# A change to a kernel

A Trainium2 kernel in raw Bass. Each change is traced through the code before it is run; then its result is given, and at the end why.

## The inputs

From the reference program:

~~~python
kernel_name = 'mk_gps_d1_gnn_r8_9db351'
~~~

The reference program's inputs, by name, type and shape:

~~~text
x: float32 [6250, 256]
src: int32 [200000]
dst: int32 [200000]
edge_weight: float32 [200000]
L0_mix_Wqkv: float32 [768, 256]
L0_mix_bqkv: float32 [768]
L0_mix_Wproj: float32 [256, 256]
L0_mix_bproj: float32 [256]
L0_mix_temperature: float32 [1, 8, 1, 1]
L0_ffn_gate_w: float32 [256, 8]
L0_ffn_gate_b: float32 [8]
L0_ffn_w1: float32 [8, 256, 1024]
L0_ffn_b1: float32 [8, 1024]
L0_ffn_w2: float32 [8, 1024, 256]
L0_ffn_b2: float32 [8, 256]
~~~

## The kernel

This version passes the check below. Parts that the changes do not touch are left out, as marked.

~~~python
import math
from contextlib import ExitStack, contextmanager
import concourse.bass as bass
from concourse import mybir
F32 = mybir.dt.float32
I32 = mybir.dt.int32
ALU = mybir.AluOpType
ACT = mybir.ActivationFunctionType
AX = mybir.AxisListType
P = 128
D = 256
SEG = 125
NPAR = 8
Z, QO, QL, FS, FO, CO, SO, D1 = range(NPAR)
LEVELS = 7
TWO_PI_A = 6.28125
TWO_PI_B = 0.0019350051879882812
TWO_PI_C = 2 * math.pi - TWO_PI_A - TWO_PI_B
ROUND = 12582912.0
PI_IN = 3.1415925
@contextmanager
def a_semaphore(nc, name):
    held = nc.alloc_semaphore(name)
    yield held
    nc.clear_and_free_semaphores([held])
class Writes:
    def __init__(self, nc, ctx, steps):
        self.L = steps // SEG
        self.W = 2 * self.L
        self.MOST = SEG * self.W // (4 * (P - 1)) + 1
        self.rows = nc.dram_tensor("write_rows", (SEG * self.W, WORDS), F32, kind="Internal").ap()
        self.nrun = ctx.enter_context(nc.sbuf_tensor("nrun", [1, 1], I32))
        self.ident = ctx.enter_context(nc.sbuf_tensor("ident", [P, P], F32))
        self.ones = ctx.enter_context(nc.sbuf_tensor("ones", [P, P], F32))
        self.base = ctx.enter_context(nc.sbuf_tensor("base", [P, SEG + 1], F32))
        self.moved = ctx.enter_context(nc.sbuf_tensor("moved", [P, SEG], F32))
def rotation_matrix(nc, ctx, wr, mT_out, zeroed):
    B = P - 1
    nrun, ident = wr.nrun, wr.ident
    FAR = float(1 << 22)
    def sem(n):
        return ctx.enter_context(a_semaphore(nc, n))
    with ExitStack() as c:
        def sb(n, s, t=F32):
            return c.enter_context(nc.sbuf_tensor(n, s, t))
        def ps(n):
            return c.enter_context(nc.psum_tensor(n, [P, 512], F32))
        X2 = range(2)
        number = sb("number", [P, 2]); past = sb("past", [P, 2]); inside = sb("inside", [P, 2]); begun = sb("begun", [P, 2, SEG]); shift = sb("shift", [P, 2])
        at = sb("at", [P, 2]); idx = sb("idx", [P, 2], I32); got = sb("got", [P, 2, WORDS])
        lane = [sb(f"lane{k}", [P, 1]) for k in range(2)]; ends = [sb(f"end{k}", [P, 1]) for k in range(2)]; alpha = sb("alpha", [P, 1]); beta = sb("beta", [P, 1])
# ... lines 52 to 62 stand in the diff
        HI = sb("HI", [P, 2, 5 * P])
        ST = [sb(f"ST{x}", [P, P]) for x in X2]
        own = [[sb(f"own{b}{x}", [P, D]) for x in X2] for b in X2]
        RR = [sb(f"R{x}", [P, D]) for x in X2]
# ... lines 67 to 76 stand in the diff
        s_zx = sem("zrow_kept"); s_wts = sem("wt_kept"); s_vs = sem("v_kept"); s_m = sem("m_updated"); s_keep = sem("keep_ready")
        s_setup = sem("n_ready"); s_dc = sem("loop_dve"); s_own = sem("own_rows"); s_R = sem("r_ready"); s_gc = sem("loop_pool")
        s_c = sem("loop_consts"); s_go = sem("pool_goes_on"); s_fin = sem("mt_in_psum"); s_mo = sem("mt_kept"); s_out = sem("mt_stored")
        mt = sb("mt", [P, 2, D])
        s_ln = sem("lane_consts"); s_en = sem("lane_ends"); s_dx = sem("index_chain"); s_ix = sem("rows_wanted"); s_got = [sem(f"rows_got{x}") for x in X2]; s_dd = sem("decode_chain"); s_par = sem("params_ready")
        INDEX, DECODE = 4, 3
        LAST = LEVELS - 1
        def power(x, k):
            if k == LAST:
                return None, HI[:, x, 4 * P:5 * P]
            t = QP[x][k % 2][:, :] if k < 4 else HI[:, x, (k - 4) * 2 * P:(k - 3) * 2 * P]
            return t[:, 0:P], t[:, P:2 * P]
        def gap(k):
            return 1 << k if k >= 4 else 0
        def turns(eng, body):
            cnt = eng.value_load(nrun[0:1, 0:1], min_val=1, max_val=wr.MOST)
            with eng.Fori(0, cnt) as j:
                for b in range(2):
                    body(j * 2 + b, b)
            return cnt * 2
        ROWS0 = 16
        zero = sb("zero", [P, ROWS0, zeroed.shape[1]]); s_zero = sem("zeros"); s_zeroed = sem("dram_zeroed")
        with nc.Block() as block:
            @block.gpsimd
            def _(g):
                for k in range(2):
                    g.iota(lane[k][:, :], pattern=[[0, 1]], base=k + 1, channel_multiplier=1, allow_small_or_imprecise_dtypes=True).then_inc(s_ln, 1)
                g.iota(number[:, :], pattern=[[B, 2]], base=-1, channel_multiplier=1, allow_small_or_imprecise_dtypes=True).then_inc(s_ln, 1)
                g.memset(got[:, :, :], 0.0).then_inc(s_ln, 1)
                g.iota(rowk[:, :], pattern=[[D, D]], base=0, channel_multiplier=0, allow_small_or_imprecise_dtypes=True).then_inc(s_c, 1)
                def fetched(turn):
                    g.wait_ge(s_ix, turn + 1); g.sem_inc(s_go, 1)
                    for x in X2:
                        g.indirect_dma_start(out=got[:, x, :], out_offset=None, in_=wr.rows, in_offset=bass.IndirectOffsetOnAxis(ap=idx[:, x:x + 1], axis=0),
                                             bounds_check=SEG * wr.W - 1, oob_is_err=False).then_inc(s_got[x], 16)
                g.wait_ge(s_ln, 4)
                fetched(0)
                g.memset(M[:, :, :], 0.0).then_inc(s_c, 1)
                g.wait_ge(s_c, 2)
                for k in range(2):
                    g.tensor_copy(M[:, k, k * P:(k + 1) * P], ident[:, :]).then_inc(s_c, 1)
                fetched(1)
                for x in X2:
                    g.memset(HI[:, x, :], 0.0).then_inc(s_c, 1)
                    g.memset(own[1][x][:, :], 0.0).then_inc(s_c, 1)
                    g.memset(V[1][x][:, D:D + 1], 0.0).then_inc(s_c, 1)
                g.memset(WT[:, :, :, :], 0.0).then_inc(s_c, 1)
                g.wait_ge(s_c, 11)
                g.engine_nop().then_inc(s_m, 1)
                g.engine_nop().then_inc(s_wts, 1)
                g.engine_nop().then_inc(s_R, 1)
                g.memset(zero[:, :, :], 0.0).then_inc(s_zero, 1)
                def body(i, b):
                    fetched(i + 2)
                    g.wait_ge(s_setup, i * 2 + 2); g.sem_inc(s_go, 1)
                    g.wait_ge(s_wts, i + 1); g.sem_inc(s_go, 1)
                    for x in X2:
                        g.tensor_scalar(r2[:, :], rowk[:, :], nxt[b][:, x, 1:2], nxt[b][:, x, 3:4], ALU.is_equal, ALU.mult).then_inc(s_gc, 1)
                        g.wait_ge(s_own, i * 2 + (x + 1)); g.sem_inc(s_go, 1)
                        g.tensor_scalar(r1[:, :], own[b][x][:, :], nxt[b][:, x, 4:5], None, ALU.mult).then_inc(s_gc, 1)
                        g.wait_ge(s_gc, i * 4 + (2 * x + 2)); g.sem_inc(s_go, 1)
                        g.tensor_tensor(RR[x][:, :], r1[:, :], r2[:, :], ALU.add).then_inc(s_R, 1)
                        g.wait_ge(s_R, i * 2 + (x + 2)); g.sem_inc(s_go, 1)
# ... lines 140 to 172 stand in the diff
                    z = gap(k + 1)
                    if k < LAST - 1:
                        put(pq[x][:, z:P], pk, qk[:, z:P])
                        put(pq[x][:, P:2 * P - z], qk, pk[:, 0:P - z]).then_inc(s_lv, 1)
                    elif k == LAST - 1:
                        put(pq[x][:, 0:P - z], qk, pk[:, 0:P - z]).then_inc(s_lv, 1)
                    if k:
                        pe.wait_ge(s_st, i * (2 * LEVELS) + (2 * (k - 1) + x + 1))
                        put(pst[x][:, gap(k):P], pk, ST[x][:, gap(k):P], start=False).then_inc(s_sp, 1)
                def chain_v(x, i, b):
                    pe.wait_ge(s_m, i * 2 + (x + 1))
                    pe.wait_ge(s_wts, i + 1)
                    pe.matmul(pv[:, 0:D], WT[:, x, 0, :], M[:, 0, :], start=True, stop=False)
                    pe.matmul(pv[:, 0:D], WT[:, x, 1, :], M[:, 1, :], start=False, stop=True).then_inc(s_v, 1)
# ... lines 187 to 193 stand in the diff
                for x in X2:
# ... lines 195 to 214 stand in the diff
                        pe.wait_ge(s_st, i * (2 * LEVELS) + (2 * LAST + x + 1))
                        pe.wait_ge(s_R, i * 2 + (x + 2))
                        for r in range(2):
                            last = pe.matmul(pw[:, x * D + r * P:x * D + (r + 1) * P], RR[x][:, r * P:(r + 1) * P], ST[x][:, :], start=True, stop=True)
                    last.then_inc(s_wt, 1)
                    for x in X2:
                        sum_begun(x, i + 1)
                done = turns(pe, body)
                for x in X2:
                    chain_v(x, done, 0)
                    chain_d(x, done, 0)
                pe.wait_ge(s_m, done * 2 + 3)
                for a in range(2):
                    for b in range(2):
                        last = pe.transpose(pd[a][:, b * P:(b + 1) * P], M[:, b, a * P:(a + 1) * P], ident[:, :])
                last.then_inc(s_fin, 1)
            @block.scalar
            def _(a):
# ... lines 233 to 240 stand in the diff
                def power_kept(x, i, k):
                    a.wait_ge(s_lv, i * (2 * LAST) + (2 * k + x + 1))
                    z = gap(k + 1)
                    if k == LAST - 1:
                        out, src = HI[:, x, 4 * P:5 * P - z], pq[x][:, 0:P - z]
                    elif k < 3:
                        out, src = QP[x][(k + 1) % 2][:, z:2 * P - z], pq[x][:, z:2 * P - z]
                    else:
                        out, src = HI[:, x, (k - 3) * 2 * P + z:(k - 2) * 2 * P - z], pq[x][:, z:2 * P - z]
                    a.activation(out, src, ACT.Copy).then_inc(s_p[x], 1)
                def sum_kept(x, i, k):
                    a.wait_ge(s_sp, i * (2 * LEVELS) + (2 * k + x + 1))
# ... lines 253 to 262 stand in the diff
                            if k < LAST:
                                power_kept(x, i, k)
# ... lines 265 to 275 stand in the diff
                    a.wait_ge(s_v, i * 2 + 2)
                    a.activation(WT[:, :, :, :].rearrange("p x a b -> p (x a b)"), pw[:, :], ACT.Copy).then_inc(s_wts, 1)
                done = turns(a, body)
                for x in X2:
# ... lines 280 to 312 stand in the diff
                    last.then_inc(s_m, 1)
                def indices(turn):
                    base = turn * INDEX
                    first = isinstance(turn, int) and turn == 0
                    if first:
                        v.tensor_scalar(past[:, :], number[:, :], 0.0, None, ALU.is_lt).then_inc(s_dx, 1)
                    else:
                        v.tensor_scalar(number[:, :], number[:, :], 2.0 * B, None, ALU.add).then_inc(s_dx, 1)
                    v.wait_ge(s_dx, base + 1)
                    for x in X2:
                        v.scalar_tensor_tensor(begun[:, x, :], wr.base[:, 0:SEG], number[:, x:x + 1], wr.moved[:, :], ALU.is_le, ALU.mult)
                    if first:
                        v.scalar_tensor_tensor(past[:, :], number[:, :], wr.base[:, SEG:SEG + 1], past[:, :], ALU.is_ge, ALU.add).then_inc(s_dx, 1)
                    else:
                        v.tensor_scalar(past[:, :], number[:, :], wr.base[:, SEG:SEG + 1], None, ALU.is_ge).then_inc(s_dx, 1)
                    v.wait_ge(s_dx, base + 2)
                    v.tensor_reduce(shift[:, :], begun[:, :, :], AX.X, ALU.max)
                    v.tensor_scalar(inside[:, :], past[:, :], -1.0, 1.0, ALU.mult, ALU.add).then_inc(s_dx, 1)
                    v.wait_ge(s_dx, base + 3)
                    v.scalar_tensor_tensor(at[:, :], past[:, :], FAR, shift[:, :], ALU.mult, ALU.add).then_inc(s_dx, 1)
                    v.wait_ge(s_dx, base + 4)
                    v.tensor_tensor(idx[:, :], at[:, :], number[:, :], ALU.add).then_inc(s_ix, 1)
                def decoded(turn, b):
                    base = turn * DECODE
                    p = par[b]
                    for x in X2:
                        v.wait_ge(s_got[x], turn * 16 + 16)
                    v.tensor_copy(p[:, :, FS:FO + 1], got[:, :, 0:2])
                    v.tensor_scalar(p[:, :, QL], got[:, :, 0], float(D - 1), None, ALU.add)
                    v.scalar_tensor_tensor(p[:, :, QO], got[:, :, 1], lane[0][:, 0:1], got[:, :, 2], ALU.add, ALU.subtract)
                    v.tensor_scalar(vl[:, :], got[:, :, 2], 0.25, beta[:, 0:1], ALU.is_equal, ALU.mult).then_inc(s_dd, 1)
                    v.wait_ge(s_dd, base + 1)
                    v.scalar_tensor_tensor(p[:, :, D1], vl[:, :], alpha[:, 0:1], inside[:, :], ALU.add, ALU.mult).then_inc(s_dd, 1)
                    v.wait_ge(s_dd, base + 2)
                    v.tensor_tensor(p[:, :, CO:SO + 1], got[:, :, 3:5], p[:, :, D1:D1 + 1].to_broadcast([P, 2, 2]), ALU.mult)
                    v.scalar_tensor_tensor(zt[:, :], got[:, :, 0], lane[1][:, 0:1], p[:, :, D1], ALU.add, ALU.mult).then_inc(s_dd, 1)
                    v.wait_ge(s_dd, base + 3)
                    v.tensor_scalar(p[:, :, Z], zt[:, :], -1.0, None, ALU.add).then_inc(s_par, 1)
                v.wait_ge(s_ln, 4)
                indices(0)
                for k in range(2):
                    v.tensor_scalar(ends[k][:, :], lane[0][:, :], (1.0, float(P))[k], None, ALU.is_equal).then_inc(s_en, 1)
                v.wait_ge(s_en, 2)
                v.tensor_scalar(alpha[:, :], ends[0][:, :], -1.0, 1.0, ALU.mult, ALU.add).then_inc(s_en, 1)
                v.tensor_tensor(beta[:, :], ends[0][:, :], ends[1][:, :], ALU.subtract).then_inc(s_en, 1)
                v.wait_ge(s_en, 4)
                decoded(0, 0)
# ... lines 360 to 381 stand in the diff
                v.wait_ge(s_fin, 1)
                for a in range(2):
                    v.tensor_copy(mt[:, a, :], pd[a][:, 0:D]).then_inc(s_mo, 1)
            @block.sync
            def _(sp):
                sp.wait_ge(s_zero, 1)
                whole, rest = divmod(zeroed.shape[0], P)
                for r in range(0, whole, ROWS0):
                    n = min(ROWS0, whole - r)
                    sp.dma_start(zeroed[r * P:(r + n) * P, :].rearrange("(p n) c -> p n c", n=n), zero[:, 0:n, :]).then_inc(s_zeroed, 16)
                sp.dma_start(zeroed[whole * P:, :], zero[0:rest, 0, :]).then_inc(s_zeroed, 16)
                sp.wait_ge(s_zeroed, 16 * (-(-whole // ROWS0) + 1))
                sp.wait_ge(s_mo, 2)
                sp.dma_start(mT_out.rearrange("(a p) c -> p a c", p=P), mt[:, :, :]).then_inc(s_out, 16)
                sp.wait_ge(s_out, 16)
def dram_rows(ap1d, parts, n, at=0):
    return bass.AP(tensor=ap1d.tensor, offset=at, ap=[[0, parts], [1, n]])
class Chain:
    def __init__(self, eng, sem, base=0):
        self.eng, self.sem, self.base, self.n = eng, sem, base, 0
    def link(self, ins):
        self.n += 1
        ins.then_inc(self.sem, 1)
        self.eng.wait_ge(self.sem, self.base + self.n)
def over_tiles(eng, first, body, last):
    with eng.Fori(0, (last - first) // 2) as h:
        for b in range(2):
            body(h * 2 + (first + b), (first + b) % 2, h)
T = 125
NT = 50
H = 8
DH = 32
E_N = 8
C = 256
QKV = 3 * C
MAIN = DH // 2 * DH
PR = MAIN + DH // 2
FEAT = PR + 1 + DH
TAIL = FEAT - MAIN
KW = MAIN + DH + DH // 2
VW = DH + 1
G5 = 5
SCALE = DH ** 0.25
EPS_N = 1e-12
NCK = 4
class AttentionWeights:
    def __init__(self, nc, ctx):
        def sb(n, s, t=F32):
            return ctx.enter_context(nc.sbuf_tensor("aw_" + n, s, t))
# ... lines 431 to 435 left out
        self.s_w = ctx.enter_context(a_semaphore(nc, "attention_weights"))
# ... lines 437 to 452 left out
def steps_and_moments(nc, wr, aw, src, dst, ew, x_dram, xT_dram, wqkvT, bqkv, start_loads):
    L, W = wr.L, wr.W
    nrun, ident, ones = wr.nrun, wr.ident, wr.ones
# ... lines 456 to 458 left out
    with ExitStack() as c:
        c.callback(nc.all_engine_barrier)
        def sb(n, s, t=F32):
            return c.enter_context(nc.sbuf_tensor("st_" + n, s, t))
        def sem(n):
            return c.enter_context(a_semaphore(nc, "st_" + n))
        def ps(n):
            return c.enter_context(nc.psum_tensor("st_ps_" + n, [P, 512], F32))
        ki = sb("ki", [SEG, W], I32); kf = sb("kf", [SEG, W]); own = sb("own", [SEG, W]); joins = sb("joins", [SEG, W]); scr = sb("scr", [SEG, W])
        big = sb("big", [SEG, 4 * W + 3 * L])
        slot, runs, vw, keep = (big[:, k * W:(k + 1) * W] for k in range(4))
        th, va, same = (big[:, 4 * W + k * L:4 * W + (k + 1) * L] for k in range(3))
# ... lines 471 to 494 left out
        S = [ps(f"s{h}") for h in range(HG)]
        p_p = [ps(f"p{g}") for g in range(2)]; p_m = ps("m"); p_xk = ps("xk")
# ... lines 497 to 507 left out
        with nc.Block() as block:
# ... lines 509 to 521 left out
            def _(g):
# ... lines 523 to 525 left out
                g.memset(ident[:, :], 0.0).then_inc(po, 1)
                g.memset(tri[:, :], 1.0).then_inc(po, 1)
                g.iota(starts[:, :], pattern=[[W, SEG]], base=0, channel_multiplier=0, allow_small_or_imprecise_dtypes=True).then_inc(po, 1)
                g.memset(eps[:, :], 1e-5).then_inc(s_c, 1)
                g.iota(row_i[:, :], pattern=[[0, 1]], base=0, channel_multiplier=1).then_inc(s_c, 1)
                g.iota(col_a[:, :], pattern=[[0, 4 * NCK], [1, DH]], base=0, channel_multiplier=0, allow_small_or_imprecise_dtypes=True).then_inc(s_c, 1)
                g.iota(col_i, pattern=[[1, 4 * NCK], [1, DH]], base=1, channel_multiplier=0).then_inc(s_c, 1)
                g.wait_ge(po, 6)
                g.affine_select(out=ident[:, :], in_=ident[:, :], compare_op=ALU.not_equal, fill=1.0,
                                base=0, pattern=[[-1, P]], channel_multiplier=1).then_inc(po, 1)
                g.affine_select(out=tri[:, :], in_=tri[:, :], compare_op=ALU.is_gt, fill=0.0,
                                base=0, pattern=[[1, SEG + 1]], channel_multiplier=-1).then_inc(tr, 1)
# ... lines 538 to 544 left out
                for s in range(FIRST, PAST):
                    if s == BASE_SLOT - 5:
                        g.wait_ge(ijfree, 1)
                        g.sem_inc(s_go, 1)
                        g.iota(slot, pattern=[[1, W]], base=1, channel_multiplier=0, allow_small_or_imprecise_dtypes=True).then_inc(sloti, 1)
# ... lines 550 to 559 left out
            def _(v):
# ... lines 561 to 573 left out
                def tile():
# ... lines 575 to 580 left out
                    if s == BASE_SLOT:
                        v.wait_ge(bs, 1)
                        v.tensor_copy(wr.base[:, :], p_xk[:, 0:SEG + 1])
                        v.tensor_tensor(wr.moved[:, :], starts[:, :], p_xk[:, 0:SEG], ALU.subtract).then_inc(based, 1)
                    t = s - 1
                    if 0 <= t < NT:
# ... lines 587 to 590 left out
                        v.tensor_tensor(kr[t % 3][:, :, 0:P].rearrange("p g (h d) -> p g h d", d=DH), kvs[t % 6][:, 0:C].rearrange("p (g h d) -> p g h d", g=2, d=DH),
                                        r[t % 2][:, :].rearrange("p (g h) -> p g h", g=2).unsqueeze(3).to_broadcast([T, 2, HG, DH]), ALU.mult).then_inc(v_kr, 1)
                    t = s
                    if 0 <= t < NT:
                        v.wait_ge(a_k2, t + 1)
                        tied(v.tensor_reduce(n2[:, :], heads(k2[t % 2][:, :]), AX.X, ALU.add))
# ... lines 597 to 621 left out
                v.tensor_scalar(col_a[:, :], col_a[:, :], row[:, 0:1], None, ALU.is_equal).then_inc(s_sc, 1)
                v.wait_ge(s_sc, 6)
                v.scalar_tensor_tensor(aw.pick[:, :, :].rearrange("p k c -> p (k c)"), col_b[:, :], row[:, 0:1], col_a[:, :], ALU.is_equal, ALU.add).then_inc(s_sc, 1)
# ... lines 625 to 640 left out
                v.tensor_scalar(va, fi, float(D), None, ALU.is_lt)
                link(v.tensor_scalar(vb, fj, float(D), None, ALU.is_lt))
                v.tensor_scalar(fi, fi, float(D - 1), None, ALU.min)
                link(v.tensor_scalar(fj, fj, float(D - 1), None, ALU.min))
                tile()
                link(v.tensor_tensor(same, fi, fj, ALU.is_equal))
                link(v.tensor_tensor(pr, same, vb, ALU.mult))
# ... lines 648 to 654 left out
                link(v.tensor_tensor(same, same, pr, ALU.add))
                tile()
                v.scalar_tensor_tensor(kf2[:, :, 0], fj, float(D), fi, ALU.mult, ALU.add)
                v.tensor_scalar(pr, pr, 65536.0, 131072.0, ALU.mult, ALU.add)
                link(v.scalar_tensor_tensor(vb, fi, float(D), fj, ALU.mult, ALU.add))
# ... lines 660 to 667 left out
                for o in range(2):
                    link(v.scalar_tensor_tensor(kf2[:, :, o], same, 0.5, kf2[:, :, o], ALU.mult, ALU.add))
                v.memset(joins[:, 0:1], 0.0)
                link(v.tensor_tensor(joins[:, 1:W], kf[:, 1:W], runs[:, 0:W - 1], ALU.is_equal))
# ... lines 672 to 675 left out
                link(v.tensor_tensor(own[:, :], own[:, :], vw, ALU.mult))
                tile()
                link(v.tensor_tensor(scr[:, :], joins[:, :], own[:, :], ALU.mult))
                v.tensor_tensor(keep, keep, scr[:, :], ALU.add)
                link(v.tensor_tensor(own[:, :], own[:, :], scr[:, :], ALU.subtract))
# ... lines 681 to 685 left out
                v.tensor_tensor_scan(scr[:, :], keep, own[:, :], 0.0, ALU.mult, ALU.add)
# ... lines 687 to 689 left out
                v.tensor_copy(own[:, :], scr[:, :])
                link(v.scalar_tensor_tensor(keep[:, 0:W - 1], runs[:, 0:W - 1], 0.0, vw[:, 1:W], ALU.is_ge, ALU.mult))
                v.wait_ge(po, 6)
                link(v.tensor_tensor_scan(vw, keep, zero1[:, 0:1].bitcast(F32).to_broadcast([SEG, W]), 0.0, ALU.add, ALU.add))
# ... lines 694 to 707 left out
                for b in range(BITS):
# ... lines 709 to 711 left out
                    link(v.scalar_tensor_tensor(then.bitcast(F32), bit, 0.0, now.bitcast(F32), ALU.is_equal, ALU.mult))
# ... lines 713 to 716 left out
                    v.copy_predicated(own[:, 0:W - s], bit[:, s:W], own[:, s:W])
# ... lines 718 to 722 left out
                v.tensor_scalar(free, last_key, D - 1, None, ALU.bitwise_and).then_inc(nums, 1)
                v.tensor_scalar(bit, last_key, 8, D - 1, ALU.logical_shift_right, ALU.bitwise_and).then_inc(nums, 1)
# ... lines 725 to 727 left out
                link(v.tensor_scalar(turns_f[:, :], wr.base[0:1, SEG:SEG + 1], 1.0 / (4 * (P - 1)), 0.499, ALU.mult, ALU.add))
# ... lines 729 to 755 left out
            def _(pe):
                def turned(s):
# ... lines 758 to 761 left out
                    if 0 <= s + 2 < NT:
                        pe.wait_ge(a_xn, s + 3)
                        for k in range(2):
                            last = pe.transpose(p_xk[:, k * T:(k + 1) * T], xn[(s + 2) % 3][:, k * P:(k + 1) * P], ident[0:T, 0:T])
                    if 0 <= s - 1 < NT:
                        pe.wait_ge(v_kr, s)
                        for g in range(2):
                            last = pe.transpose(p_xk[:, (2 + g) * T:(3 + g) * T], kr[(s - 1) % 3][:, g, 0:P], ident[0:T, 0:T])
# ... lines 770 to 829 left out
            def _(a):
                def turned_kept(s):
# ... lines 832 to 838 left out
                    a.activation(XK[s % 4][:, lo:hi, :], p_xk[:, lo * 2 * T:hi * 2 * T].rearrange("p (o c) -> p o c", c=2 * T), ACT.Copy).then_inc(a_xk, 1)
# ... lines 840 to 870 left out
                for s in range(FIRST, PAST):
                    if s == LAST_SLOT:
                        a.wait_ge(comp, 1)
                        a.activation(words[:, :, 3], own[:, :], ACT.Copy).then_inc(laid, 1)
                        a.activation(words[:, :, 4], joins[:, :], ACT.Copy).then_inc(laid, 1)
                        free = (kf[:, :].bitcast(I32), ki[:, :])[BITS % 2]
                        for k, field in enumerate((free, scr[:, :].bitcast(I32))):
                            a.wait_ge(nums, k + 1)
                            a.activation(words[:, :, k], field, ACT.Copy, scale=float(D)).then_inc(laid, 1)
                    tile(s)
                    if s == 1:
                        own2 = own[:, :].rearrange("p (l o) -> p l o", o=2)
# ... lines 883 to 886 left out
                    if s == 6:
# ... lines 888 to 890 left out
                        for o, sign in enumerate((-1.0, 1.0)):
                            a.activation(oth2[:, :, o], va, ACT.Copy, scale=sign).then_inc(sind, 1)
TW = 2 * T
NU = NT // 2
def attend(nc, aw, xT_dram, mT_dram, x_dram, x1, xn2, logits, x1_dram, out_dram):
    with ExitStack() as c:
        c.callback(nc.all_engine_barrier)
        def sb(n, s, t=F32):
            return c.enter_context(nc.sbuf_tensor("at_" + n, s, t))
        def sem(n):
            return c.enter_context(a_semaphore(nc, "at_" + n))
        def ps(n):
            return c.enter_context(nc.psum_tensor("at_ps_" + n, [P, 512], F32))
# ... lines 904 to 909 left out
        ident = sb("ident", [P, P]); BD = sb("BD", [P, P])
# ... lines 911 to 922 left out
        S = [ps(f"s{h}") for h in range(HG)]
        p_a = ps("a"); p_y = ps("y"); p_r = ps("r"); p_g = ps("g")
# ... lines 925 to 936 left out
        with nc.Block() as block:
# ... lines 938 to 952 left out
            def _(g):
                g.memset(ident[:, :], 0.0).then_inc(s_c, 1)
# ... lines 955 to 957 left out
                g.affine_select(out=ident[:, :], in_=ident[:, :], compare_op=ALU.not_equal, fill=1.0, base=0,
# ... lines 959 to 961 left out
                for u in range(NU):
                    g.wait_ge(s_x[u % 4], 32 * (u // 4) + 32)
                    g.sem_inc(s_go, 1)
                    g.tensor_tensor(xs[u % 4][:, :, :], xs[u % 4][:, :, :], bp[:, :].unsqueeze(1).to_broadcast([T, 2, C]), ALU.add).then_inc(s_xb, 1)
            @block.tensor
            def _(pe):
# ... lines 968 to 995 left out
                def y_begun(u):
# ... lines 997 to 999 left out
                    for w, m in ((DIAG, sq[u % 2]), (LIN, lin)):
                        for g in range(2):
                            pe.matmul(two(p_y)[:, g, :], w[:, g, :], m[:, g, :], start=(w is DIAG and g == 0), stop=False, skip_group_check=True)
# ... lines 1003 to 1022 left out
                def turned(u):
# ... lines 1024 to 1026 left out
                    for t in range(2):
                        for k in range(2):
                            at = (2 * t + k) * T
                            last = pe.transpose(p_g[:, at:at + T], xn2[:, 2 * u + t, k * P:(k + 1) * P], ident[0:T, 0:T])
# ... lines 1031 to 1039 left out
                for k in range(NCK):
                    last = pe.transpose(p_a[:, k * P:(k + 1) * P], pick[:, k, :], ident[:, :])
                last.then_inc(s_pt, 1)
                for g in range(2):
                    pe.wait_ge(s_es, g + 1)
                    for k in range(NCK):
                        at = DH + k * P
                        last = pe.transpose((p_y, p_r)[g][:, k * P:(k + 1) * P], E[:, g, at:at + P], ident[:, :])
                    last.then_inc(s_et, 1)
                pe.wait_ge(s_pn, 1)
                for g in range(2):
# ... lines 1051 to 1053 left out
                    pe.matmul(p_g[:, g * P:(g + 1) * P], Er[:, g, 0, :, :].rearrange("p a i -> p (a i)"), ident[:, :], start=False, stop=True)
                    last = pe.matmul(p_g[:, (2 + g) * P:(3 + g) * P], Er[:, g, 1, :, :].rearrange("p a i -> p (a i)"), ident[:, :], start=True, stop=True)
# ... lines 1056 to 1094 left out
            def _(a):
# ... lines 1096 to 1112 left out
                def xnT_of(u):
# ... lines 1114 to 1116 left out
                    a.activation(xnT[:, :, :, :].rearrange("p t k c -> p (t k c)"), p_g[:, 0:2 * TW], ACT.Copy).then_inc(a_xt, 1)
                a.wait_ge(s_pt, 1)
                a.activation(npick[:, :, :].rearrange("p k c -> p (k c)"), p_a[:, :], ACT.Copy, scale=-1.0).then_inc(s_pn, 1)
# ... lines 1120 to 1140 left out
            def _(v):
# ... lines 1142 to 1187 left out
                def logits_kept(u):
                    v.wait_ge(p_l, u + 1)
                    v.tensor_tensor(logits[:, 2 * u:2 * u + 2, :], p_g[0:T, 0:2 * E_N].rearrange("p (t e) -> p t e", e=E_N),
                                    gb[:, :].unsqueeze(1).to_broadcast([T, 2, E_N]), ALU.add).then_inc(v_l, 1)
# ... lines 1192 to 1205 left out
                for g in range(2):
                    v.tensor_scalar(Er[:, g, 0, :, :], E[:, g, 0:DH].unsqueeze(1).to_broadcast([P, 4, DH]), quad[:, g:g + 1], None, ALU.mult)
                    v.tensor_scalar(Er[:, g, 1, :, :], E[:, g, FEAT + DH // 2 - DH:].unsqueeze(1).to_broadcast([P, 4, DH]), lins[:, g:g + 1], None, ALU.mult)
# ... lines 1209 to 1251 left out
def route(nc, lg, xn, buf_dram):
    with ExitStack() as c:
        c.callback(nc.all_engine_barrier)
        def sb(n, s, t=F32):
            return c.enter_context(nc.sbuf_tensor("ro_" + n, s, t))
        def sem(n):
            return c.enter_context(a_semaphore(nc, "ro_" + n))
# ... lines 1259 to 1262 left out
        p_c = c.enter_context(nc.psum_tensor("ro_c", [P, 512], F32)); p_s = c.enter_context(nc.psum_tensor("ro_s", [P, 512], F32))
# ... lines 1264 to 1266 left out
        with nc.Block() as block:
# ... lines 1268 to 1279 left out
            def _(v):
# ... lines 1281 to 1283 left out
                def each(a):
                    return a[:, :].unsqueeze(2).to_broadcast([T, NT, E_N])
                ch.link(v.tensor_reduce(m[:, :], lg[:, :, :], AX.X, ALU.max))
                v.tensor_tensor(lg[:, :, :], lg[:, :, :], each(m), ALU.subtract).then_inc(s_e, 1)
                v.wait_ge(s_ex, 1)
                ch.link(v.tensor_reduce(m[:, :], lg[:, :, :], AX.X, ALU.add))
                ch.link(v.reciprocal(m[:, :], m[:, :]))
                ch.link(v.tensor_tensor(lg[:, :, :], lg[:, :, :], each(m), ALU.mult))
                ch.link(v.tensor_reduce(coef[:, :], lg[:, :, :], AX.X, ALU.max))
                ch.link(v.tensor_tensor(oh[:, :, :], lg[:, :, :], each(coef), ALU.is_equal))
                ch.link(v.tensor_tensor(lg[:, :, :], oh[:, :, :], w8[:, :, :], ALU.mult))
                ch.link(v.tensor_reduce(idx[:, :], lg[:, :, :], AX.X, ALU.max))
                v.tensor_tensor(oh[:, :, :], lg[:, :, :], each(idx), ALU.is_equal).then_inc(s_oh, 1)
# ... lines 1297 to 1305 left out
                ch.link(v.tensor_reduce(pos[:, :], ex[:, :, :], AX.X, ALU.add))
                v.tensor_scalar(idx[:, :], idx[:, :], -float(ROOM), float(E_N * ROOM), ALU.mult, ALU.add)
                ch.link(v.tensor_scalar(pos[:, :], pos[:, :], -1.0, None, ALU.add))
                ch.link(v.tensor_scalar(kept[:, :], pos[:, :], float(CAP), None, ALU.is_lt))
# ... lines 1310 to 1314 left out
            def _(g):
                g.iota(w8[:, :, :], pattern=[[0, NT], [-1, E_N]], base=E_N, channel_multiplier=0, allow_small_or_imprecise_dtypes=True).then_inc(s_c, 1)
# ... lines 1317 to 1320 left out
                g.affine_select(out=tri[:, :], in_=tri[:, :], compare_op=ALU.is_ge, fill=0.0, base=0,
                                pattern=[[1, T]], channel_multiplier=-1).then_inc(s_c, 1)
                g.iota(tok[:, :], pattern=[[T, NT]], base=1, channel_multiplier=1, allow_small_or_imprecise_dtypes=True).then_inc(s_c, 1)
# ... lines 1324 to 1329 left out
def experts(nc, buf_dram, w1, b1p, w2, b2, x1_dram, out_dram):
    with ExitStack() as c:
        c.callback(nc.all_engine_barrier)
        def sb(n, s, t=F32):
            return c.enter_context(nc.sbuf_tensor("ex_" + n, s, t))
        def sem(n):
            return c.enter_context(a_semaphore(nc, "ex_" + n))
        KC, FC, TT = C // P, HID // P, -(-ROOM // P)
# ... lines 1338 to 1340 left out
        ident = sb("ident", [P, P]); b1s = sb("b1", [P, E_N, FC]); b2s = sb("b2", [P, E_N, C])
# ... lines 1342 to 1347 left out
        p_x = [c.enter_context(nc.psum_tensor(f"ex_x{b}", [P, 512], F32)) for b in range(2)]
        p_h = [c.enter_context(nc.psum_tensor(f"ex_h{b}", [P, 512], F32)) for b in range(2)]
        p_y = [c.enter_context(nc.psum_tensor(f"ex_y{b}", [P, 512], F32)) for b in range(2)]
# ... lines 1351 to 1354 left out
        with nc.Block() as block:
# ... lines 1356 to 1370 left out
            def _(g):
                g.memset(ident[:, :], 0.0).then_inc(s_c, 1)
                g.wait_ge(s_c, 1)
                g.affine_select(out=ident[:, :], in_=ident[:, :], compare_op=ALU.not_equal, fill=1.0, base=0,
# ... lines 1375 to 1404 left out
            def _(pe):
                pe.wait_ge(s_c, 2)
                def turned(e, n):
# ... lines 1408 to 1412 left out
                    for j in range(4):
                        m = P if q * 4 + j < TT - 1 else LAST
                        last = pe.transpose(p_x[n % 2][:, j * P:j * P + m], xr[0:m, b, q * 4 + j, k * P:(k + 1) * P], ident[0:m, 0:m])
# ... lines 1416 to 1418 left out
                for e in range(E_N):
# ... lines 1420 to 1422 left out
                    for q, (lo, hi) in enumerate(halves):
# ... lines 1424 to 1443 left out
            def _(a):
                a.wait_ge(s_b, 32)
                def xT_kept(e, n):
                    k, (lo, hi) = n // 2, halves[n % 2]
                    a.wait_ge(s_xp, e * 4 + n + 1)
                    a.activation(XT[e % 2][:, k, lo:hi], p_x[n % 2][:, 0:hi - lo], ACT.Copy).then_inc(s_xk, 1)
                for n in range(4):
                    xT_kept(0, n)
                for e in range(E_N):
                    for q, (lo, hi) in enumerate(halves):
# ... lines 1454 to 1463 left out
            def _(v):
# ... lines 1465 to 1470 left out
                def tokens_of(e):
# ... lines 1472 to 1478 left out
                    v.tensor_scalar(none[:, :], xr[:, b, :, C], 0.0, float(NONE), ALU.is_equal, ALU.mult).then_inc(s_nn, 1)
                    v.wait_ge(s_nn, e + 1)
                    v.scalar_tensor_tensor(idx[b][:, :], xr[:, b, :, C], -1.0, none[:, :], ALU.add, ALU.add).then_inc(s_ix, 1)
                def finished(e, q):
# ... lines 1483 to 1485 left out
                    v.tensor_tensor(yo[:, :, :], yo[:, :, :], xr[:, b, js, C + 1:C + 2].to_broadcast([P, HB, C]), ALU.mult).then_inc(s_m, 1)
                    v.wait_ge(s_m, n + 1)
                    v.tensor_scalar(below[:, :, :], yo[:, :, :], F_MAX, None, ALU.is_le)
                    v.tensor_scalar(sign[:, :, :], yo[:, :, :], -F_MAX, None, ALU.is_lt).then_inc(s_f, 1)
# ... lines 1490 to 1512 left out
def gps_layer(nc, x, src, dst, edge_weight, wqkvT, bqkv, wprojT, bproj, temperature, gate_w, gate_b, w1, b1p, w2, b2, out):
# ... lines 1514 to 1517 left out
    with ExitStack() as keep:
# ... lines 1519 to 1526 left out
      with ExitStack() as c:
          def sb(n, s, t=F32):
              return c.enter_context(nc.sbuf_tensor(n, s, t))
# ... lines 1530 to 1557 left out
~~~

## The check

Each version is built for the chip and then run in the instruction-level simulator with its race detector on. The run must end, and the outputs must be finite and agree with the reference within bounds. A version can fail by a data race, a semaphore race, a deadlock, NaN or inf, wrong values, a read of memory that it has not written, or a refusal by the build. The simulator fills memory that was never written with NaN and refuses most reads of bytes that still belong to an earlier tile.

## Change 1, to the kernel above

~~~diff
--- before.py
+++ after.py
@@ -52,11 +52,11 @@
         vl = sb("vl", [P, 2]); zt = sb("zt", [P, 2])
         par = [sb(f"par{b}", [P, 2, NPAR]) for b in X2]
         nxt = [sb(f"nxt{b}", [P, 2, 5]) for b in X2]
-        zx = sb("zx", [P, 2, P])
-        q3 = sb("q3", [P, 3, P]); pred = [sb(f"pred{x}", [P, 3]) for x in X2]
-        e1 = sb("e1", [P, P]); e2 = sb("e2", [P, P])
+        zx = [sb(f"zx{b}", [P, 2, P]) for b in X2]
+        q3 = sb("q3", [P, 2, 3, P]); pred = sb("pred", [P, 2, 3]); same = sb("same", [P, 2]); lasts = sb("lasts", [P, 2])
+        e1 = sb("e1", [P, 2, P]); e2 = sb("e2", [P, 2, P])
         rowk = sb("rowk", [P, D])
-        NN = [[sb(f"N{b}{x}", [P, P]) for x in X2] for b in X2]
+        NB = [sb(f"N{b}", [P, 2, P]) for b in X2]; NN = [[t[:, x, :] for x in X2] for t in NB]
         NT = [sb(f"NT{x}", [P, P]) for x in X2]
         NI = [sb(f"NI{x}", [P, P]) for x in X2]
         QP = [[sb(f"QP{x}{h}", [P, 2 * P]) for h in range(2)] for x in X2]
@@ -67,10 +67,10 @@
         r1 = sb("r1", [P, D]); r2 = sb("r2", [P, D])
         WT = sb("WT", [P, 2, 2, P])
         M = sb("M", [P, 2, D]); kp = sb("kp", [P, 2])
-        V = [[sb(f"V{b}{x}", [P, D + 1]) for x in X2] for b in X2]
+        VB = [sb(f"V{b}", [P, 2, D + 1]) for b in X2]; V = [[t[:, x, :] for x in X2] for t in VB]
         pq = [ps(f"pq{x}") for x in X2]
         pst = [ps(f"pss{x}") for x in X2]
-        pv = ps("pv"); pd = [ps(f"pd{r}") for r in range(2)]; pw = ps("pw")
+        pv = ps("pv"); pdb = c.enter_context(nc.psum_tensor("pd", [P, 2, 512], F32)); pd = [pdb[:, r, :] for r in range(2)]; pw = ps("pw")
         s_nt = sem("nt_in_psum"); s_sp = sem("st_in_psum"); s_lv = sem("level_in_psum"); s_q = sem("nt_kept"); s_st = sem("st_kept")
         s_p = [sem(f"power_kept{x}") for x in X2]; s_ni = sem("ni_ready")
         s_zr = sem("zrow_in_psum"); s_v = sem("v_in_psum"); s_dl = sem("delta_in_psum"); s_wt = sem("wt_in_psum")
@@ -140,33 +140,32 @@
                     for x in X2:
                         g.wait_ge(s_setup, i * 2 + (x + 3)); g.sem_inc(s_go, 1)
                         g.wait_ge(s_sp, i * (2 * LEVELS) + (x + 1)); g.sem_inc(s_go, 1)
-                        g.tensor_tensor(NI[x][:, :], NN[1 - b][x][:, :], ident[:, :], ALU.add).then_inc(s_ni, 1)
+                        g.tensor_tensor(NI[x][:, :], NN[1 - b][x], ident[:, :], ALU.add).then_inc(s_ni, 1)
                 for x in X2:
                     g.wait_ge(s_setup, x + 1); g.sem_inc(s_go, 1)
-                    g.tensor_tensor(NI[x][:, :], NN[0][x][:, :], ident[:, :], ALU.add).then_inc(s_ni, 1)
+                    g.tensor_tensor(NI[x][:, :], NN[0][x], ident[:, :], ALU.add).then_inc(s_ni, 1)
                 turns(g, body)
             @block.tensor
             def _(pe):
                 def put(out, lhsT, rhs, start=True):
                     return pe.matmul(out, lhsT, rhs, start=start, stop=True, skip_group_check=True)
-                def zrow(i, b, zx_done=None, vs_done=None):
+                def zrow(i, b):
                     pe.wait_ge(s_par, i + 1)
-                    if zx_done is not None:
-                        pe.wait_ge(s_zx, zx_done)
-                        pe.wait_ge(s_vs, vs_done)
+                    if not (isinstance(i, int) and i == 0):
+                        pe.wait_ge(s_zx, i)
                     for x in X2:
                         last = pe.transpose(pv[:, D + x * P:D + (x + 1) * P], par[b][:, x, Z:Z + 1].to_broadcast([P, P]), ident[:, :])
                     last.then_inc(s_zr, 1)
                 def n_turned(x, i, b):
                     pe.wait_ge(s_setup, i * 2 + (x + 1))
-                    pe.transpose(pq[x][:, 0:P], NN[b][x][:, :], ident[:, :]).then_inc(s_nt, 1)
+                    pe.transpose(pq[x][:, 0:P], NN[b][x], ident[:, :]).then_inc(s_nt, 1)
                 def sum_begun(x, i):
                     pe.wait_ge(s_ni, i * 2 + (x + 1))
                     pe.transpose(pst[x][:, 0:P], NI[x][:, :], ident[:, :]).then_inc(s_sp, 1)
                 def level(x, i, b, k):
                     if k == 0:
                         pe.wait_ge(s_q, i * 2 + (x + 1))
-                        qk, pk = NT[x][:, :], NN[b][x][:, :]
+                        qk, pk = NT[x][:, :], NN[b][x]
                     else:
                         pe.wait_ge(s_p[x], i * LAST + k)
                         qk, pk = power(x, k)
@@ -187,7 +186,7 @@
                 def chain_d(x, i, b):
                     pe.wait_ge(s_vs, i * 2 + (x + 2))
                     for r in range(2):
-                        last = pe.matmul(pd[r][:, 0:D + 1], own[1 - b][x][:, r * P:(r + 1) * P], V[1 - b][x][:, :], start=True, stop=True)
+                        last = pe.matmul(pd[r][:, 0:D + 1], own[1 - b][x][:, r * P:(r + 1) * P], V[1 - b][x], start=True, stop=True)
                     last.then_inc(s_dl, 1)
                 pe.wait_ge(s_c, 11)
                 zrow(0, 0)
@@ -195,20 +194,20 @@
                     n_turned(x, 0, 0)
                 for x in X2:
                     sum_begun(x, 0)
+                zrow(1, 1)
                 def body(i, b):
                     for k in range(LEVELS):
                         for x in X2:
                             level(x, i, b, k)
                         if k == 0:
-                            zrow(i + 1, 1 - b, i + 1, i * 2 + 1)
                             chain_v(0, i, b)
                         if k == 1:
                             chain_d(0, i, b)
                         if k == 3:
-                            pe.wait_ge(s_zx, i + 2)
                             chain_v(1, i, b)
                         if k == 4:
                             chain_d(1, i, b)
+                    zrow(i + 2, b)
                     for x in X2:
                         n_turned(x, i + 1, 1 - b)
                     for x in X2:
@@ -233,8 +232,9 @@
                 def v_kept(x, i, b):
                     a.wait_ge(s_v, i * 2 + (x + 1))
                     a.activation(V[1 - b][x][:, 0:D], pv[:, 0:D], ACT.Copy, scale=V[1 - b][x][:, D:D + 1]).then_inc(s_vs, 1)
-                def zrow_kept():
-                    a.activation(zx[:, :, :].rearrange("p a b -> p (a b)"), pv[:, D:2 * D], ACT.Copy).then_inc(s_zx, 1)
+                def zrow_kept(i, b):
+                    a.wait_ge(s_zr, i + 1)
+                    a.activation(zx[b][:, :, :].rearrange("p a b -> p (a b)"), pv[:, D:2 * D], ACT.Copy).then_inc(s_zx, 1)
                 def nt_kept(x, i):
                     a.wait_ge(s_nt, i * 2 + (x + 1))
                     a.activation(NT[x][:, :], pq[x][:, 0:P], ACT.Copy).then_inc(s_q, 1)
@@ -253,10 +253,10 @@
                     a.activation(ST[x][:, gap(k):P], pst[x][:, gap(k):P], ACT.Copy).then_inc(s_st, 1)
                 a.wait_ge(s_c, 11)
                 a.sem_inc(s_vs, 1)
-                a.wait_ge(s_zr, 1)
-                zrow_kept()
+                zrow_kept(0, 0)
                 for x in X2:
                     nt_kept(x, 0)
+                zrow_kept(1, 1)
                 def body(i, b):
                     for k in range(LEVELS):
                         for x in X2:
@@ -265,11 +265,10 @@
                             sum_kept(x, i, k)
                         if k == 0:
                             v_kept(0, i, b)
-                            a.wait_ge(s_zr, i + 2)
-                            a.wait_ge(s_setup, i * 2 + 2)
-                            zrow_kept()
                         if k == 3:
                             v_kept(1, i, b)
+                    a.wait_ge(s_setup, i * 2 + 2)
+                    zrow_kept(i + 2, b)
                     for x in X2:
                         nt_kept(x, i + 1)
                     a.wait_ge(s_wt, i + 1)
@@ -280,33 +279,41 @@
                     v_kept(x, done, 0)
             @block.vector
             def _(v):
-                def found(x, i, b):
-                    base = i * 8 + 4 * x
-                    zrow, p, n = zx[:, x, :], par[b], nxt[b]
-                    for k, q in enumerate((Z, QO, QL)):
-                        last = v.scalar_tensor_tensor(q3[:, k, :], zrow, p[:, x, q:q + 1], zrow, ALU.is_lt, ALU.mult)
+                def searched(i, b):
+                    base = i * 5
+                    p = par[b]
+                    for x in X2:
+                        zrow = zx[b][:, x, :]
+                        for k, q in enumerate((Z, QO, QL)):
+                            last = v.scalar_tensor_tensor(q3[:, x, k, :], zrow, p[:, x, q:q + 1], zrow, ALU.is_lt, ALU.mult)
                     last.then_inc(s_dc, 1)
                     v.wait_ge(s_dc, base + 1)
-                    v.tensor_reduce(pred[x][:, :], q3[:, :, :], AX.X, ALU.max).then_inc(s_dc, 1)
+                    v.tensor_reduce(pred[:, :, :].rearrange("p x k -> p (x k)"), q3[:, :, :, :].rearrange("p x k c -> p (x k) c"), AX.X, ALU.max).then_inc(s_dc, 1)
+                def matrices(i, b):
+                    base = i * 5
+                    p, n = par[b], nxt[b]
                     v.wait_ge(s_dc, base + 2)
-                    v.tensor_copy(n[:, x, 2:4], p[:, x, CO:SO + 1])
-                    v.tensor_tensor(n[:, x, 0:2], pred[x][:, 0:2], p[:, x, FS:FO + 1], ALU.max).then_inc(s_dc, 1)
-                    v.wait_ge(s_dc, base + 3)
-                    v.tensor_scalar(n[:, x, 4:5], n[:, x, 0:1], p[:, x, FS:FS + 1], p[:, x, CO:CO + 1], ALU.is_equal, ALU.mult)
-                    v.tensor_scalar(e1[:, :], zrow, n[:, x, 0:1], n[:, x, 2:3], ALU.is_equal, ALU.mult)
-                    v.tensor_scalar(e2[:, :], zrow, n[:, x, 1:2], n[:, x, 3:4], ALU.is_equal, ALU.mult).then_inc(s_dc, 1)
+                    v.tensor_tensor(n[:, :, 0:2], pred[:, :, 0:2], p[:, :, FS:FO + 1], ALU.max).then_inc(s_dc, 1)
+                    v.tensor_copy(n[:, :, 2:4], p[:, :, CO:SO + 1]).then_inc(s_dc, 1)
+                    v.tensor_tensor(lasts[:, :], pred[:, :, 2], p[:, :, Z], ALU.is_equal)
                     v.wait_ge(s_dc, base + 4)
-                    v.tensor_tensor(NN[b][x][:, :], e1[:, :], e2[:, :], ALU.add).then_inc(s_setup, 1)
-                    v.wait_ge(s_setup, i * 2 + (x + 1))
-                def rows_of(x, b):
+                    v.tensor_tensor(same[:, :], n[:, :, 0], p[:, :, FS], ALU.is_equal)
+                    for x in X2:
+                        v.tensor_scalar(e1[:, x, :], zx[b][:, x, :], n[:, x, 0:1], n[:, x, 2:3], ALU.is_equal, ALU.mult)
+                        last = v.tensor_scalar(e2[:, x, :], zx[b][:, x, :], n[:, x, 1:2], n[:, x, 3:4], ALU.is_equal, ALU.mult)
+                    last.then_inc(s_dc, 1)
+                    v.wait_ge(s_dc, base + 5)
+                    v.tensor_tensor(n[:, :, 4], same[:, :], p[:, :, CO], ALU.mult)
+                    v.tensor_tensor(NB[b][:, :, :], e1[:, :, :], e2[:, :, :], ALU.add).then_inc(s_setup, 2)
+                    v.wait_ge(s_setup, i * 2 + 2)
+                def rows_of(b):
                     p = par[b]
-                    v.tensor_scalar(V[b][x][:, D:D + 1], pred[x][:, 2:3], p[:, x, Z:Z + 1], p[:, x, D1:D1 + 1], ALU.is_equal, ALU.mult)
-                    v.tensor_scalar(own[b][x][:, :], rowk[:, :], p[:, x, FS:FS + 1], None, ALU.is_equal).then_inc(s_own, 1)
+                    v.tensor_tensor(VB[b][:, :, D], lasts[:, :], p[:, :, D1], ALU.mult)
+                    for x in X2:
+                        v.tensor_scalar(own[b][x][:, :], rowk[:, :], p[:, x, FS:FS + 1], None, ALU.is_equal).then_inc(s_own, 1)
                 def m_update(x, i):
                     v.wait_ge(s_dl, i * 2 + (x + 1))
-                    for r in range(2):
-                        last = v.tensor_scalar(kp[:, r:r + 1], pd[r][:, D:D + 1], -1.0, 1.0, ALU.mult, ALU.add)
-                    last.then_inc(s_keep, 1)
+                    v.tensor_scalar(kp[:, :], pdb[:, :, D], -1.0, 1.0, ALU.mult, ALU.add).then_inc(s_keep, 1)
                     v.wait_ge(s_keep, i * 2 + (x + 1))
                     for r in range(2):
                         last = v.scalar_tensor_tensor(M[:, r, :], M[:, r, :], kp[:, r:r + 1], pd[r][:, 0:D], ALU.mult, ALU.add)
@@ -360,22 +367,21 @@
                 indices(1)
                 v.wait_ge(s_c, 11)
                 v.wait_ge(s_zx, 1)
-                for x in X2:
-                    found(x, 0, 0)
-                    rows_of(x, 0)
+                searched(0, 0)
+                matrices(0, 0)
+                rows_of(0)
                 decoded(1, 1)
                 indices(2)
                 def body(i, b):
                     v.wait_ge(s_zx, i + 2)
                     v.wait_ge(s_R, i * 2 + 1)
-                    found(0, i + 1, 1 - b)
+                    searched(i + 1, 1 - b)
                     m_update(0, i)
-                    rows_of(0, 1 - b)
-                    found(1, i + 1, 1 - b)
+                    matrices(i + 1, 1 - b)
                     decoded(i + 2, b)
+                    m_update(1, i)
+                    rows_of(1 - b)
                     indices(i + 3)
-                    m_update(1, i)
-                    rows_of(1, 1 - b)
                 done = turns(v, body)
                 for x in X2:
                     m_update(x, done)
~~~

### Trace

1. Hunks in order.
   - Allocations: `zx` becomes two buffers by parity. `q3`, `pred`, `e1`, `e2` gain an x axis, and `same` and `lasts` are new. `NB` and `VB` are parents of the `NN` and `V` views. `pd` becomes one two-bank PSUM tensor `pdb`.
   - Pool: `NN[..][x]` is used as a view.
   - PE: `zrow(i, b)` now waits `s_par >= i+1` and `s_zx >= i`. `zrow(1, 1)` joins the prologue, and `zrow(i + 2, b)` moves to the end of the levels. The waits `pe.wait_ge(s_zx, i + 2)` and `s_vs` go.
   - ACT: `zrow_kept(i, b)` waits `s_zr`. There is a second call in the prologue, and the body call moves after the levels.
   - DVE: `found` splits into `searched` and `matrices` (5 increments of `s_dc` a turn, `s_setup` by 2). `rows_of` runs once for both x. `m_update` fills `kp` in one instruction, and the body is reordered.

2. Shapes and operands. `pdb[:, :, D]` is [P, 2] with a step of 512 words along the partition, one element in each of two banks. It is the only PSUM input of its instruction. The banks are pq 2, pss 2, pv 1, pd 2, pw 1, which makes 8. The reduce takes [P, 6, 128] into [P, 6]. `VB[:, :, D]`, `lasts` and `p[:, :, D1]` are all [P, 2]. All operands start at partition 0, so the two-quadrant hang has no case. SBUF grows by about 3.5 KiB, and the total cannot be formed from the printed lines.

3. `s_dc` counts. Turn 0: the last q3 makes 1, the reduce 2, `n[:, :, 0:2]` 3, the copy 4, the last e2 5. The waits are 1, 2, 4, 5. Turn 1 has base 5 and repeats. `same` and `n[:, :, 4]` are separated by the wait for base+5, whose increment comes from a later instruction of the same queue. `lasts` is read in `rows_of` after `s_setup >= i*2+2`. The read-after-write warning of the Trainium skill's VectorE page is met at each of these places.

4. Is `then_inc(s_setup, 2)` sound? Values go 0, 2, 4. Waits such as `i * 2 + (x + 1)` pass at the jump, later than before for x=0 and never early. The Trainium skill speaks of compute semaphores stepping by 1. No printed line shows a builder check against 2, so this remains a small doubt.

5. Does `zx` get overwritten early? `zrow_kept(i+2, b)` writes `zx[b]`, last read by `matrices(i, b)`. ACT first does `a.wait_ge(s_setup, i * 2 + 2)`, which is that very turn. For i=0 this is `s_setup >= 2`, from `matrices(0, 0)`. Closed. DVE reads turn i+1 after `s_zx >= i+2`. `zrow_kept(j)` is increment j+1, so the count fits.

6. `V`, `own`, `nxt`, `NB` reuse. `rows_of(1 - b)` overwrites `own[1-b]` and column D of `VB[1-b]`, read by `chain_d(1, i)` and ACT's `scale`. `m_update(1, i)` waits `s_dl >= 2i+2` just before, and `chain_d(1)` follows `v_kept(1)` through `s_vs`. Pool's reads for turn i-1 are covered by `v.wait_ge(s_R, i * 2 + 1)`. `NB[1-b]` is written after `m_update(0, i)`, past PE's level 0 of turn i-1. `par[b]` is overwritten by `decoded(i+2, b)` when turn i's `rows_of(b)` ran a body earlier. All ordered.

7. Deadlock? Body i of DVE needs `s_zx >= i+2` (ACT's previous body, or the prologue for i=0), then `s_dl >= 2i+1` from PE at k=1. It then needs rows from `fetched(i+2)`, which opens Pool's body i and wants `s_ix >= i+3`; the prologue's three `indices` give 3 for i=0. PE's `chain_v(1, i)` wants `s_m >= 2i+2`, from `m_update(0, i)`. `zrow(i+2)` wants `s_par >= i+3`, from `decoded(i+2)`, which stands before `m_update(1, i)`. ACT's `zrow_kept(i+2)` follows all its level copies. No cycle. On the last trip `zrow(done+1)` finds `par` from `decoded(done+1)`.

8. The `pv` bank holds both `pv[:, 0:D]` (`chain_v`) and `pv[:, D:2 * D]` (`zrow`): 512 fp32, one 2 KiB bank. The PSUM page of the Trainium skill says a TensorE write and a ScalarE read in one bank and quadrant collide even at disjoint columns. So each PE write must be ordered against each ACT read.
   - PE `zrow(i+2)` against ACT `v_kept(1, i)`: `chain_d(1, i)` waited `s_vs >= 2i+3` at k=4. With the initial `a.sem_inc(s_vs, 1)`, `v_kept(1, i)` is exactly 2i+3. Ordered.
   - `chain_v(0, i+1)` against ACT `zrow_kept(i+2)`, middle trip: PE waits `s_wts >= i+2`, raised by the WT activation after `zrow_kept(i+2)` on ACT's FIFO queue. Ordered.
   - `zrow(1, 1)` against `zrow_kept(0, 0)`: `s_zx >= 1`. Ordered.

9. First trip of the same pair: `chain_v(0, 0)` against `zrow_kept(1, 1)`. PE issues `zrow(1, 1)`, then `level(0, 0, 0, 0)`, `level(1, 0, 0, 0)`, then `chain_v(0, 0)`. What does PE wait for after `zrow(1, 1)`?
   - `level` at k=0 waits `s_q >= 1` and `s_q >= 2`. Those come from `nt_kept(0, 0)` and `nt_kept(1, 0)`, which ACT runs before `zrow_kept(1, 1)`.
   - `chain_v(0, 0)` waits `s_m >= 1` and `s_wts >= 1`. Both are met by Pool's `engine_nop` after `s_c >= 11`.
   - `s_p` is first waited on at k=1, after `chain_v(0, 0)`.
   
   None depends on ACT's read of `pv[:, D:2 * D]`, which starts only once `s_zr` reaches 2. The next wait on `s_zx` is in `zrow(2, 0)`, after all levels.

10. Did the earlier form order it? There `zrow(1, ...)` and `chain_v(0, 0)` were issued together. ACT ran `v_kept(0, 0)`, which waits `s_v`, before `zrow_kept`, and `chain_v(1)` waited `s_zx >= i+2`. Here ACT reads the row before `v_kept(0, 0)`, and the `s_zx` wait is gone. Four fp32 matmuls into `pq` separate the two on PE, so in time they may miss each other, but no semaphore orders them.

11. Weighing. Values, counts and buffer reuse hold, and no wait is unmeetable. The one open pair is the `pv` bank on the first trip: a PE write to columns 0..255 against an ACT read of columns 256..511, unordered. A detector that goes by order should report a PSUM bank conflict. One that goes by simulated overlap or exact bytes may miss it. The forecast is a data race, with a pass as the alternative.

Verdict before the run: it fails with a data race (chance of passing: 36 in 100).

### Result

The version failed with a data race.

~~~text
PsumBankConflict: PSUM bank conflict (core 0): PE WRITE(pv) and the earlier Activation READ(pv) both use PSUM bank 4, partitions 0-31, and nothing orders them: the earlier instruction is Activation instruction #716 and engine PE is only synchronized with Activation instructions through #715.
Prior Instruction I-6086 : ACT Activation wait:S[zrow_in_psum]>=2 out=[dt.float32@zx1_set:[[256, 128], [1, 256]]] in=[dt.float32@pv_set+256:[[512, 128], [1, 256]], 0, 1, 0] func=ActivationFunctionType.Copy  update:S[zrow_kept]++1
Current Instruction I-5752 :  PE Matmult wait:S[wt_kept]>=R[PE_tmp_5749] out=[dt.float32@pv_set:[[512, 128], [1, 256]]] in=[dt.float32@M_set:[[512, 128], [1, 256]], dt.float32@WT_set:[[512, 128], [1, 128]]] start_tensor_calc=True stop_tensor_calc=False tile_size=(128, 128) tile_position=(0, 0) 
~~~

## Trying a fix

Step 9 found this pair. PE WRITE(pv) at `dt.float32@pv_set` is `chain_v(0, 0)`. The Activation READ(pv) at `pv_set+256` into `zx1_set` is `zrow_kept(1, 1)`, instruction #716, while PE is synchronized only through #715. A repair can make PE wait for `s_zx` 2 before that write; only the prologue row lacks such an order.

~~~diff
--- before.py
+++ after.py
@@ -196,4 +196,5 @@
                     sum_begun(x, 0)
                 zrow(1, 1)
+                pe.wait_ge(s_zx, 2)
                 def body(i, b):
                     for k in range(LEVELS):
~~~

The second increment of `s_zx` comes from the read itself, so PE cannot start `chain_v(0, 0)` before it. ACT needs only `s_zr` at 2 and the two `nt_kept` inputs, all issued by PE before the new wait, so no cycle arises. Later trips are ordered by `s_wts`, and no count changes. The remaining risk is a fault hidden behind this one, such as the step of 2 on `s_setup` or an unprinted line. Chance of passing: 88 in 100.

The patched version passed the check.

The pass confirms that the pair in `pv` was the only fault this check met and that `then_inc(s_setup, 2)` builds; the patched version was not run on a chip. The patch cures the fault and keeps the whole change. Standing before the loop, the wait also holds back the two k=0 `level` calls, which write other banks, so their overlap with ACT's first-trip read is given up. A wait just before `chain_v(0, 0)` would be enough.

## Why change 1 failed

The rule is the one that step 8 gives: a TensorE write and a ScalarE read in one bank and quadrant need an order even at disjoint columns.

Before the change, ACT ran `v_kept(0, i, b)`, which waits `s_v`, ahead of `zrow_kept()`, so the read followed the write of `chain_v(0, i, b)`. PE's wait on `s_zx` kept `chain_v(1, i, b)` behind that read.

A chip can be harmed: the page that step 8 names measures error 1004 and mostly wrong read data for such a pair when the accesses overlap. Whether they overlap here was not run.

The trace in hindsight. Step 9 decided it, on the bank and the rule that step 8 gave. Step 8's middle-trip order through `s_wts` >= i+2 recounts correctly and holds in the patched version.

Step 11 doubted whether the checker goes by order or by overlap; the message settles it, since it objects that nothing orders the pair. The step 4 doubt over `then_inc(s_setup, 2)` is settled for this check, since the patched version keeps the line and passes. Step 7 did not trace the prologue's `zrow(1, 1)` wait for `s_par` >= 2; `decoded(1, 1)` meets it before the loop. No deciding step rested on left-out lines.

To carry over. When a PSUM read is moved from inside a loop into the prologue, list every access to that bank by another engine, reads included, up to the end of the first trip, and find what orders each one before or after the read. A wait that orders the middle trips may already be met by its initial increment.
